# A change to a kernel

A Trainium2 kernel in raw Bass. Each change is traced through the code before it is run; then its result is given, and at the end why.

## The inputs

From the reference program:

~~~python
kernel_name = 'mk_xattn_seq_d4_seqx_r4_2c7aa2'
~~~

The reference program's inputs, by name, type and shape:

~~~text
x: float32 [4, 1024, 256]
ctx_2048: float32 [4, 154, 512]
mask_S_fk1: float32 [1024]
mask_S_fk0: float32 [1024]
L0_xattn_Wq: float32 [256, 1024]
L0_xattn_Wk: float32 [512, 1024]
L0_xattn_Wv: float32 [512, 1024]
L0_xattn_Wo: float32 [1024, 256]
L0_xattn_bo: float32 [256]
L0_xattn_token_indices_A: int32 [2]
L0_xattn_token_indices_B: int32 [2]
L1_xattn_wq: float32 [256, 256]
L1_xattn_wk: float32 [512, 64]
L1_xattn_wv: float32 [512, 64]
L1_xattn_wo: float32 [256, 256]
L1_xattn_norm_w: float32 [256]
L2_xattn_Wq: float32 [256, 1024]
L2_xattn_Wk: float32 [512, 1024]
L2_xattn_Wv: float32 [512, 1024]
L2_xattn_Wo: float32 [1024, 256]
L2_xattn_bo: float32 [256]
L2_xattn_token_indices_A: int32 [2]
L2_xattn_token_indices_B: int32 [2]
L3_xattn_wq: float32 [256, 256]
L3_xattn_wk: float32 [512, 64]
L3_xattn_wv: float32 [512, 64]
L3_xattn_wo: float32 [256, 256]
L3_xattn_norm_w: float32 [256]
~~~

## The kernel

This version passes the check below. Parts that the changes do not touch are left out, as marked.

~~~python
from contextlib import ExitStack
import concourse.bass as bass
from concourse import mybir
F32 = mybir.dt.float32
F32R = mybir.dt.float32r
BF16 = mybir.dt.bfloat16
I32 = mybir.dt.int32
ALU = mybir.AluOpType
ACT = mybir.ActivationFunctionType
AX_X = mybir.AxisListType.X
P = 128
B, S, C = 4, 1024, 256
KEYS, CT = 154, 512
REST = KEYS - P
H = 16
DW, DN = 64, 16
KVN = 4
TOK = 512
KC, KCT = C // P, CT // P
ALLK = B * KEYS
WI = H * DW
# ... lines 22 to 25 left out
def split3(lhs_hi, lhs_lo, rhs_hi, rhs_lo):
    return ((lhs_hi, rhs_hi), (lhs_hi, rhs_lo), (lhs_lo, rhs_hi))
def scratch_tensors(nc):
    def d(name, shape, dt):
        return nc.dram_tensor("scratch_" + name, shape, dt).ap()
    return dict(
        stream=d("stream", (B, 2, P, KC, TOK), F32),
        maskrows=d("maskrows", (2, 6, TOK), BF16),
        keyrows=d("keyrows", (2, 6, KEYS), BF16),
        wq_hi=d("wq_hi", (2, P, KC, WI), F32), wq_lo=d("wq_lo", (2, P, KC, WI), F32),
        wo_hi=d("wo_hi", (2, P, H // 2, C), F32), wo_lo=d("wo_lo", (2, P, H // 2, C), F32),
        nq_hi=d("nq_hi", (2, P, KC, C), F32), nq_lo=d("nq_lo", (2, P, KC, C), F32),
        no_hi=d("no_hi", (2, P, KC, C), F32), no_lo=d("no_lo", (2, P, KC, C), F32),
        wk_hi=d("wk_hi", (2, P, H // 2, ALLK), F32), wk_rest=d("wk_rest", (2, P, H // 2, B * REST), F32),
        wk_lob=d("wk_lob", (2, P, H // 2, ALLK), BF16), wk_hib=d("wk_hib", (2, P, H // 2, ALLK), BF16),
        nk_hi=d("nk_hi", (2, KVN * DN, ALLK), F32),
# ... lines 42 to 48 stand in the diff
    with ctx:
        def sb(name, shape, dt=F32):
            return ctx.enter_context(nc.sbuf_tensor(name, shape, dt))
        def sem(name):
            return ctx.enter_context(nc.semaphore(name))
        ident = sb("p_ident", [P, P])
        tokens_in = sb("p_tokens_in", [P, 2, 4, C])
        tokens_t = sb("p_tokens_t", [P, 2, KC, TOK])
# ... lines 57 to 59 left out
        SETS, OUTS = 4, 4
        raw = sb("p_raw", [P, SETS * 2048])
        hi = sb("p_hi", [P, SETS * 2048], F32R)
        lo = sb("p_lo", [P, SETS * 2048], F32R)
        normw = sb("p_normw", [P, KC])
        kout_hi = sb("p_kout_hi", [P, OUTS, ALLK], F32R)
        kout_hib = sb("p_kout_hib", [P, OUTS, ALLK], BF16)
        kout_lob = sb("p_kout_lob", [P, OUTS, ALLK], BF16)
        vout = sb("p_vout", [P, OUTS, 512])
        nvout = sb("p_nvout", [P, OUTS, KVN, 32])
# ... lines 70 to 78 left out
        ps = ctx.enter_context(nc.psum_tensor("p_ps", [P, 8, 512], F32))
# ... lines 80 to 95 left out
        s_st = [sem(f"p_product_stored{i}") for i in range(OUTS)]
# ... lines 97 to 100 left out
        s_pool = sem("p_pool_chain")
        block = ctx.enter_context(nc.Block())
        NX = 2 * B
        def weight_pieces(p):
            wq, wk, wv, wo = ins[f"L{2 * p}_xattn_Wq"], ins[f"L{2 * p}_xattn_Wk"], ins[f"L{2 * p}_xattn_Wv"], ins[f"L{2 * p}_xattn_Wo"]
            nq, nk, nv, no = (ins[f"L{2 * p + 1}_xattn_{w}"] for w in ("wq", "wk", "wv", "wo"))
# ... lines 107 to 121 left out
        for i, (p, name, src, st) in enumerate(pieces):
# ... lines 123 to 140 left out
        def store_job(sp, n):
# ... lines 142 to 144 left out
            if kind in ("k", "nk"):
                m = P if kind == "k" else KVN * DN
                for name, buf in (("hi", kout_hi), ("hib", kout_hib), ("lob", kout_lob)):
                    to = dr["wk_" + name][p, :, what, :] if kind == "k" else dr["nk_" + name][p]
                    of = buf[0:m, n % OUTS, :]
                    sp.dma_start(to, of.bitcast(F32) if name == "hi" else of).then_inc(stored, 32 if (kind, name) == ("nk", "lob") else 16)
                if kind == "k":
                    sp.dma_start(dr["wk_rest"][p, :, what, :], vout[:, n % OUTS, 0:B * REST]).then_inc(stored, 16)
            elif kind == "v":
# ... lines 154 to 156 left out
                sp.dma_start(to, vout[0:P if t < B else B * REST, n % OUTS, :]).then_inc(stored, 64)
            else:
                to = dr["nv"][p, what] if what < B else dr["nv_rest"][p]
                sp.dma_start(to, nvout[0:P if what < B else B * REST, n % OUTS]).then_inc(stored, 64)
        rows_ready = []
        @block.vector
        def _(dve):
            for k in range(KCT):
                dve.wait_ge(s_ct, k + 1)
                for half, (a, z) in enumerate(((0, 512), (512, ALLK))):
                    bank = (k % 2) * 2 + half
                    nc.vector.tensor_copy(ctx_hi[:, k, a:z], ps[:, bank, 0:z - a]).then_inc(s_cs, 1)
                dve.wait_ge(s_cs, 4 * k + 2)
                for half, (a, z) in enumerate(((0, 512), (512, ALLK))):
                    bank = (k % 2) * 2 + half
                    nc.vector.tensor_tensor(ctx_lo[:, k, a:z], ps[:, bank, 0:z - a], ctx_hi[:, k, a:z], ALU.subtract).then_inc(s_cs, 1)
# ... lines 173 to 183 left out
            def make_mask_values():
                dve.wait_ge(s_small, 16 * 6)
                link(nc.vector.tensor_scalar(mtmp[:], mrow[:], -1.0, 1.0, ALU.mult, ALU.add))
                link(nc.vector.tensor_scalar(mrow[:], mtmp[:], -SUPPRESS * DW ** 0.5, None, ALU.mult))
# ... lines 188 to 191 left out
            def make_key_numbers():
# ... lines 193 to 195 left out
                link(nc.vector.tensor_scalar(idxf[:, 1, :], idxf[:, 0, :], 0.0, float(KEYS), ALU.is_lt, ALU.mult))
                link(nc.vector.tensor_tensor(idxf[:, 2, :], idxf[:, 0, :], idxf[:, 1, :], ALU.add))
            def make_key_rows(p):
# ... lines 199 to 202 left out
                link(nc.vector.tensor_scalar(onehot[:, 4, :], onehot[:, 2, :], -1.0, 1.0, ALU.mult, ALU.add))
                link(nc.vector.tensor_tensor(onehot[:, 1, :], onehot[:, 0, :], onehot[:, 4, :], ALU.mult))
                for r in range(6):
                    link(nc.vector.tensor_copy(keyrow[:, p, r, :], onehot[:, 1 if r < 3 else 2, :]))
            def take_product(n, i, kind, what):
                dve.wait_ge(s_mm, n + 1)
                if n >= OUTS:
                    dve.wait_ge(s_st[n % OUTS], 64 * (n // OUTS))
                bank = 2 * (n % 3)
                if kind in ("k", "nk"):
                    m = P if kind == "k" else KVN * DN
                    parts = [(ps[0:m, bank + half, 0:z - a], a, z) for half, (a, z) in enumerate(((0, 512), (512, ALLK)))]
                    for src, a, z in parts:
                        nc.vector.tensor_copy(kout_hi[0:m, n % OUTS, a:z], src)
                        last = nc.vector.tensor_copy(kout_hib[0:m, n % OUTS, a:z], src)
                    link(last)
                    if kind == "k":
                        nc.vector.tensor_copy(vout[:, n % OUTS, 0:B * REST], ps[:, bank + 1, 0:B * REST])
                    for src, a, z in parts:
                        last = nc.vector.tensor_tensor(kout_lob[0:m, n % OUTS, a:z], src, kout_hi[0:m, n % OUTS, a:z], ALU.subtract)
                elif kind == "v":
                    m = P if what[1] < B else B * REST
                    last = nc.vector.tensor_copy(vout[0:m, n % OUTS, :], ps[0:m, bank, :])
# ... lines 226 to 232 stand in the diff
                    take_stream(i)
                for n, job in enumerate(jobs):
                    if job[0] == i:
                        take_product(n, *job)
# ... lines 237 to 246 left out
        def _(sp):
            def load_piece(i):
                if i >= SETS:
                    sp.wait_ge(s_lo, i - SETS + 1)
                p, name, src, st = pieces[i]
                sp.dma_start(view(raw, i), src).then_inc(s_w[i % SETS], 16)
# ... lines 253 to 256 left out
            with nc.allow_non_contiguous_dma(reason="columns of norm weights"):
# ... lines 258 to 272 left out
                for p in range(2):
                    for a, name in enumerate("AB"):
                        at = 4 * p + 2 * a
                        sp.dma_start(idx[:, at:at + 2], ins[f"L{2 * p}_xattn_token_indices_{name}"].rearrange("(a n) -> a n", a=1)).then_inc(s_small, 16)
# ... lines 277 to 288 left out
                for t in range(2):
                    sp.dma_start(dr["maskrows"][t:t + 1].rearrange("o (a r) n -> o a r n", a=2),
                                 mpart[:, :, :, t * TOK:(t + 1) * TOK]).then_inc(s_rowst, 16)
# ... lines 292 to 295 left out
                for h in range(OUTS):
                    sp.wait_ge(s_st[h], 64 * len(range(h, len(jobs), OUTS)))
        @block.scalar
        def _(act):
            for i, (p, name, src, st) in enumerate(pieces):
                act.wait_ge(s_w[i % SETS], 16 * (i // SETS + 1))
                wait_piece_free(act, i)
                if name == "nq":
                    act.wait_ge(s_nw, 16 * (p + 1))
                    for k in range(KC):
                        nc.scalar.activation(view(raw, i)[:, k], view(raw, i)[:, k], ACT.Copy,
                                             scale=normw[:, k:k + 1]).then_inc(s_evh, 1)
                    act.wait_ge(s_evh, KC * (p + 1))
                nc.scalar.activation(view(hi, i), view(raw, i), ACT.Copy).then_inc(s_hi, 1)
                if st is not None:
                    act.wait_ge(s_lo, i + 1)
                    stored = s_wst[sum(not used(k) for k in range(i)) % 4]
                    act.dma_start(st[0], view(hi, i).bitcast(F32)).then_inc(stored, 16)
                    act.dma_start(st[1], view(lo, i).bitcast(F32)).then_inc(stored, 16)
            for k in range(4):
                act.wait_ge(s_wst[k], 32 * 2)
        @block.gpsimd
        def _(pool):
            nc.gpsimd.memset(ident[:], 0.0).then_inc(s_pool, 1)
# ... lines 320 to 329 stand in the diff
                wait_piece_free(pool, i)
                nc.gpsimd.tensor_tensor(view(lo, i), view(raw, i), view(hi, i), ALU.subtract).then_inc(s_lo, 1)
        @block.tensor
        def _(pe):
            pe.wait_ge(s_ident, 1)
            pe.wait_ge(s_c, 16 * (B + 1))
            for k in range(KCT):
                if k >= 1:
                    pe.wait_ge(s_cs, 4 * k)
                for t in range(5):
                    n = P if t < 4 else ALLK - 512
                    bank, col = (k % 2) * 2 + (t // 4), (t % 4) * P
                    last = nc.tensor.transpose(ps[:, bank, col:col + n], ctx_in[0:n, t, k * P:(k + 1) * P], ident[0:n, 0:n])
# ... lines 343 to 351 left out
            def make_product(n, i, kind, what):
# ... lines 353 to 355 left out
                bank = 2 * (n % 3)
                wh, wl = view(hi, i), view(lo, i)
                if kind in ("k", "nk"):
                    cols = slice((what % 4) * P, (what % 4) * P + P) if kind == "k" else slice(0, KVN * DN)
                    m = P if kind == "k" else KVN * DN
                    for half, (a, z) in enumerate(((0, 512), (512, ALLK))):
                        pairs = [q for k in range(KCT) for q in split3(wh[:, k, cols], wl[:, k, cols], ctx_hi[:, k, a:z], ctx_lo[:, k, a:z])]
                        for j, (l, r) in enumerate(pairs):
                            last = nc.tensor.matmul(ps[0:m, bank + half, 0:z - a], l, r, start=(j == 0), stop=(j == len(pairs) - 1))
                else:
                    t = what[1] if kind == "v" else what
                    n_cols = 512 if kind == "v" else KVN * DN
# ... lines 368 to 370 left out
                    pairs = [q for k in range(KCT) for q in split3(tok(ctx_hi, k), tok(ctx_lo, k), wh[:, k, :], wl[:, k, :])]
                    for j, (l, r) in enumerate(pairs):
                        last = nc.tensor.matmul(ps[0:m, bank, 0:n_cols], l, r, start=(j == 0), stop=(j == len(pairs) - 1))
# ... lines 374 to 390 left out
def block_of(n, j):
    return j ^ (n % 2)
# ... lines 393 to 398 left out
def chunk_tile(c, k):
    return first_tile(4 * c) + k
def place(tile):
    return tile % KEPT
# ... lines 403 to 456 left out
        what, n, k = (entry.split() + ["0"])[:3]
# ... lines 458 to 463 left out
    return n if what in CHUNK_KEYS else n // 4
# ... lines 465 to 468 left out
def back_chunk(w, c, back=1):
    for _ in range(back):
        c, w = (c - 1, w) if c else (3, w - 1)
        if c == 1 and not there(w, c):
            c = 0
    return w, c
# ... lines 475 to 486 left out
class Signal:
    def __init__(self, sem, kinds, times=1, only=range(STEPS)):
        self.sem, self.times = sem, times
        self.number, self.value, made = {}, {}, 0
        for r in ROUNDS:
            for what, n, k, turn in WINDOW:
                if what in kinds and n in only and present(r + turn, what, n):
                    made += times
                    self.value[(r + turn, what, n, k)] = made
        for what, n, k, turn in WINDOW:
            if what in kinds:
                self.number[(what, n, k)] = len(self.number)
    def after(self, w, *key):
        return self.value.get((w, *key), 0)
def wait(eng, sem, value):
    if value > 0:
        eng.wait_ge(sem, value)
GENERAL = [(*x, m) for x in WINDOW if x[0] in ("query", "max", "turn", "output", "square", "rate")
# ... lines 505 to 507 left out
def run_layers(nc, ins, dr):
    ctx = ExitStack()
    with ctx:
        def sb(name, shape, dt=F32):
            return ctx.enter_context(nc.sbuf_tensor(name, shape, dt))
        def sem(name):
            return ctx.enter_context(nc.semaphore(name))
        def signal(name, *kinds, times=1):
            return Signal(sem(name), kinds, times)
        x = sb("x", [P, 2, KC, TOK])
# ... lines 518 to 524 stand in the diff
        w_top, n_top = (sb(a + "_top", [P, H, KEYS], BF16) for a in "wn")
        w_rest, w_aux_rest = sb("w_rest", [P, H, 32]), sb("w_aux_rest", [P, H, 32], BF16)
        n_pair_rest, n_aux_rest = sb("n_pair_rest", [P, KVN, P], F32R), sb("n_aux_rest", [P, KVN, P], BF16)
        w_val, w_val_rest = sb("w_val", [P, WI]), sb("w_val_rest", [P, 4 * DW])
        n_val, n_val_rest = sb("n_val", [P, KVN, 32]), sb("n_val_rest", [P, KVN, 32])
        x_hi, x_lo = sb("x_hi", [P, KC, TOK], F32R), sb("x_lo", [P, KC, TOK], F32R)
        xn = sb("xn", [P, KC, TOK])
        q_pair = sb("q_pair", [P, 2, 4, TOK], F32R)
        q_aux = sb("q_aux", [P, 2, 2, 4, TOK], BF16)
        probs = sb("probs", [P, 4, TOK])
        probs_rest = sb("probs_rest", [P, 4, TOK])
# ... lines 536 to 542 stand in the diff
        ident, ident_bf, ones = sb("ident", [P, P]), sb("ident_bf", [P, P], BF16), sb("ones", [P, 1])
        sel, sel_rest = sb("sel", [P, 4, 32]), sb("sel_rest", [P, 4, 32])
        general = ctx.enter_context(nc.psum_tensor("general", [P, GB, 512], F32))
# ... lines 546 to 552 stand in the diff
        cleared = sem("cleared")
        rows_cleared = sem("rows_cleared")
        filled, rows_filled = sem("filled"), sem("rows_filled")
        ident_ready = sem("ident_ready")
        masks_loaded = sem("masks_loaded")
        wide_query_loaded, key_rows_loaded, wide_out_loaded = sem("wide_query_loaded"), sem("key_rows_loaded"), sem("wide_out_loaded")
        bias_loaded = sem("bias_loaded")
        narrow_query_loaded, narrow_out_loaded = sem("narrow_query_loaded"), sem("narrow_out_loaded")
# ... lines 561 to 568 stand in the diff
        act_split, act_query, act_exp = signal("act_split", "split", "rate"), signal("act_query", "query"), signal("act_exp", "rest", "score")
        act_turn, act_keep, act_norm = signal("act_turn", "turn"), signal("act_keep", "value"), signal("act_norm", "norm")
        act_square = signal("act_square", "squares")
        dve_aux, dve_query = signal("dve_aux", "query"), signal("dve_query", "query")
        act_sums = Signal(sem("act_sums"), ("sums",), only=(0, 2))
        dve_max, dve_invert = signal("dve_max", "max"), signal("dve_invert", "inverse")
# ... lines 575 to 580 stand in the diff
        block = ctx.enter_context(nc.Block())
        def each_batch(eng, do):
            for r in ROUNDS:
                for what, n, k, turn in WINDOW:
                    if what not in ("early", "nkeys", "wkeys") and present(r + turn, what, n):
# ... lines 586 to 588 left out
        def last_query(w, c):
            before_w, before = back_chunk(w, c)
            return (before_w, "query", 4 * before + 3, 1) if before % 2 == 0 else (before_w, "query", 4 * before + 2, 0)
# ... lines 592 to 594 left out
        def _(sp):
            def load_wide_query(p, at, to):
                for i, a in enumerate(("hi", "lo")):
                    sp.dma_start(wq[i][:, :, at:to].bitcast(F32), dr["wq_" + a][p, :, :, at:to]).then_inc(wide_query_loaded, 16)
            def load_key_rows(p):
                for par in range(2):
                    a = 64 * (1 - par)
                    def every(buf):
                        return buf[a:a + 6].rearrange("p (h two) k -> p h two k", two=2)[:, :, par, :]
                    rows = dr["keyrows"][p]
                    sp.dma_start(every(w_aux), rows[:, None, 0:P].to_broadcast([6, 8, P])).then_inc(key_rows_loaded, 16)
                    sp.dma_start(every(w_top), rows[:, None, :].to_broadcast([6, 8, KEYS])).then_inc(key_rows_loaded, 16)
                for j in range(4):
                    a = 64 * (1 - j % 2)
                    rests = w_aux_rest[a:a + 6].rearrange("p (g j) k -> p g j k", j=4)
                    sp.dma_start(rests[:, :, j, 0:REST],
                                 dr["keyrows"][p][:, None, P:KEYS].to_broadcast([6, 4, REST])).then_inc(key_rows_loaded, 16)
# ... lines 612 to 614 left out
            def load_wide_out(p, at, to):
                for i, a in enumerate(("hi", "lo")):
                    sp.dma_start(wo[i][:, at:to].bitcast(F32), dr["wo_" + a][p, :, at:to]).then_inc(wide_out_loaded, 16)
            def load_narrow_query(p):
                for i, a in enumerate(("hi", "lo")):
                    sp.dma_start(nq[i][:].bitcast(F32), dr["nq_" + a][p]).then_inc(narrow_query_loaded, 16)
            def load_narrow_out(p):
                for i, a in enumerate(("hi", "lo")):
# ... lines 623 to 631 stand in the diff
                def go(dst, src, loaded=wkeys_loaded):
                    sp.dma_start(dst, src).then_inc(loaded, 16)
                def every(buf, par):
                    return buf.rearrange("p (h two) k -> p h two k", two=2)[:, :, par, :]
                if part == 0:
                    for par in range(2):
                        rows = slice(64 * par, 64 * par + 64)
                        main, rest = cols(dr["wk_hib"][p, rows], b)
                        go(every(w_top[rows], par)[:, :, 0:P], main, wtops_loaded)
                        go(every(w_top[rows], par)[:, :, P:KEYS], rest, wtops_loaded)
                elif part < 3:
                    par = part - 1
                    rows = slice(64 * par, 64 * par + 64)
                    main, _ = cols(dr["wk_hi"][p, rows], b)
                    rest = dr["wk_rest"][p, rows][..., bass.ds(b * REST, REST)]
                    for half in range(2):
                        to = slice(64 * half, 64 * half + 64)
                        go(every(w_pair[to], par).bitcast(F32), main)
                        go(every(w_rest[to], par)[:, :, 0:REST], rest)
                    main, _ = cols(dr["wk_lob"][p, rows], b)
                    go(every(w_aux[rows], par), main)
                else:
                    go(w_val[:], dr["wv"][p, bass.ds(b, 1)].rearrange("o p n -> p (o n)"))
                    for j in range(4):
                        dst = w_val_rest[32 * j:32 * j + REST].rearrange("p (g d) -> p g d", d=DW)
                        src = dr["wv_rest"][p, bass.ds(b * REST, REST)].rearrange("p (g j d) -> p g j d", j=4, d=DW)
                        go(dst, src[:, :, j, :])
            def load_narrow_keys(p, b, j):
                def go(dst, src):
                    sp.dma_start(dst, src).then_inc(nkeys_loaded, 16)
                def by_unit(src, w):
                    return src.rearrange("(u i) k -> i u k", i=DN)
                heads = lambda buf: buf.rearrange("p (u j) k -> p u j k", j=4)[:, :, j, :]
                main, rest = cols(dr["nk_hi"][p], b)
                for half in range(2):
                    to = slice(64 * half + DN * j, 64 * half + DN * j + DN)
                    go(heads(n_pair[to]).bitcast(F32), by_unit(main, P))
                    go(n_pair_rest[to, :, 32 * j:32 * j + REST].bitcast(F32), by_unit(rest, REST))
                lo, lo_rest = cols(dr["nk_lob"][p], b)
                hi, hi_rest = cols(dr["nk_hib"][p], b)
                for par in range(2):
                    to = slice(64 * par + DN * j, 64 * par + DN * j + DN)
                    odd = lambda ap: ap.rearrange("p (v two) k -> p v two k", two=2)[:, :, par, :]
                    go(odd(heads(n_aux[to])), odd(by_unit(lo, P)))
                    go(odd(n_aux_rest[to, :, 32 * j:32 * j + REST]), odd(by_unit(lo_rest, REST)))
                    go(odd(heads(n_top[to]))[:, :, 0:P], odd(by_unit(hi, P)))
                    go(odd(heads(n_top[to]))[:, :, P:KEYS], odd(by_unit(hi_rest, REST)))
                go(n_val_rest[32 * j:32 * j + REST], dr["nv_rest"][p, bass.ds(b * REST, REST)])
# ... lines 680 to 685 left out
            def load_masks():
                for t in range(2):
                    for par in range(2):
                        a = 64 * (1 - par)
                        sp.dma_start(q_aux[a:a + 6, t].rearrange("p s (j two) n -> p (s j) two n", two=2)[:, :, par, :],
                                     dr["maskrows"][t][:, None, :].to_broadcast([6, 4, TOK])).then_inc(masks_loaded, 16)
            def store_x(c, w, b):
                t = HALF[c]
                wait(sp, dve_output.sem, dve_output.after(w, "output", c, 1))
                sp.dma_start(dr["stream"][b, t], x[:, t]).then_inc(x_stored[t], 16)
                sp.wait_ge(x_stored[t], 16 * (w + 1 if c == 3 else w))
# ... lines 697 to 710 stand in the diff
                    if not present(w, what, c):
                        continue
                    b, p = w % B, w // B
# ... lines 714 to 734 stand in the diff
                        wait(sp, pool_scale.sem, pool_scale.after(w, what, c, k))
                        spread_inverses(c, k + 1)
                    elif (what, c, k) == ("output", 1, 1):
                        store_x(c, w, (w - 1) % B)
# ... lines 739 to 756 left out
                    elif what == "early" and (w, c) != (0, 0):
                        before_w, before = back_chunk(w, c)
                        key = ("split" if before % 2 == 0 else "rate", before, 0)
                        wait(sp, act_split.sem, act_split.after(before_w, *key))
                        wait(sp, pool_split.sem, pool_split.after(before_w, *key))
# ... lines 762 to 776 left out
            sp.wait_ge(rows_cleared, ROWS_CLEARED)
# ... lines 778 to 780 left out
            sp.wait_ge(cleared, CLEARED)
# ... lines 782 to 784 left out
            load_wide_out(0, 0, H // 2)
# ... lines 786 to 789 left out
            for part in range(KVN):
# ... lines 791 to 794 left out
        def _(act):
            def do(it, what, n, k):
# ... lines 797 to 800 left out
                elif what == "squares":
                    before_w, before = back_chunk(it, n)
                    wait(act, dve_output.sem, dve_output.after(source_window(it, n), "output", SOURCE[n], 3))
                    wait(act, act_split.sem, act_split.after(before_w, "split", before, 0))
                    wait(act, pool_split.sem, pool_split.after(before_w, "split", before, 0))
# ... lines 806 to 816 left out
                elif what in ("rest", "score"):
                    wait(act, pe_score.sem, pe_score.after(it, what, n, k))
                    number = pe_score.number[(what, n, k)]
                    before_w, before = back_step(it, n, 3 if what == "rest" else 1)
                    wait(act, pe_value.sem, pe_value.after(before_w, "value", before, 1))
                    if what == "rest":
                        dst = probs_rest[:, n % 4, :]
                    else:
                        dst = probs[:, k, :]
                    scale = (DW if wide(n) else DN) ** -0.5
                    nc.scalar.activation(dst, score_ps[:, number % 2, :], ACT.Exp, scale=scale).then_inc(act_exp.sem, 1)
                elif what == "turn":
                    if (it, n) == (0, 0):
                        wait(act, cleared, CLEARED)
# ... lines 831 to 833 left out
                    for j in units:
                        a = 64 * (1 - j % 2) + ROW_M
                        last = nc.scalar.activation(q_aux[a:a + 4, half_of(n), slot(n), j, :], ps[0:4].bitcast(BF16)[:, 0:TOK], ACT.Copy, scale=-1.0)
                    last.then_inc(act_turn.sem, 1)
                elif what == "value":
# ... lines 839 to 841 left out
                    for tile in (first_tile(n), first_tile(n) + 1) if wide(n) else (first_tile(n) - 1, first_tile(n)):
                        old, ago = (n // 4 - 2) % 4, int(n < 8)
                        i = (tile - chunk_tile(n // 4, 0)) // 2
                        wait(act, dve_low.sem, dve_low.after(it - ago, "low", old, i))
                        wait(act, act_norm.sem, act_norm.after(it - ago, "norm", old, i))
                        nc.scalar.activation(kept[:, place(tile), :], out_ps[:, tile % 2, :], ACT.Copy).then_inc(act_keep.sem, 1)
                elif what == "sums":
                    if n % 2 == 0:
                        wait(act, pe_value.sem, pe_value.after(it, "value", 4 * n + 3, 1))
                        wait(act, sums_stored.sem, sums_stored.after(it - (n == 0), what, 2 - n, 0))
                        nc.scalar.activation(wide_sums[:], sum_ps[:], ACT.Copy).then_inc(act_sums.sem, 1)
                elif what == "norm":
# ... lines 854 to 867 stand in the diff
            nc.gpsimd.affine_select(out=ident[:], in_=ident[:], compare_op=ALU.not_equal, fill=1.0, base=0,
                                    pattern=[[-1, P]], channel_multiplier=1).then_inc(ident_ready, 1)
            nc.gpsimd.memset(power[:], -0.5).then_inc(ident_ready, 1)
            pool.wait_ge(ident_ready, 3)
            nc.gpsimd.tensor_copy(ident_bf[:], ident[:]).then_inc(ident_ready, 1)
            pool.wait_ge(ident_ready, 4)
            def fill_rows():
                pool.wait_ge(rows_cleared, ROWS_CLEARED)
                wait(pool, pool_split.sem, pool_split.after(0, "split", 0, 0))
                done = [0]
                def diagonal(rows, pattern, first=0):
# ... lines 879 to 881 left out
                    nc.gpsimd.affine_select(out=rows, in_=rows, compare_op=ALU.not_equal, fill=1.0, base=-first,
# ... lines 883 to 895 left out
            def do(it, what, n, k):
                if what in ("split", "rate"):
                    wait(pool, act_split.sem, act_split.after(it, what, n, k))
                    nc.gpsimd.tensor_tensor(x_lo[:], xn[:], x_hi[:], ALU.subtract).then_inc(pool_split.sem, 1)
                    if (what, n, it) == ("split", 0, 0):
                        fill_rows()
                elif what == "square":
# ... lines 903 to 920 stand in the diff
            nc.vector.memset(ones[:], 1.0)
            for g in range(4):
                nc.vector.memset(sel[:, g, 8 * g:8 * g + 8], 1.0)
                for j in range(4):
                    last = nc.vector.memset(sel_rest[32 * j:32 * j + REST, g, 8 * g:8 * g + 8], 1.0)
            last.then_inc(filled, 1)
            def do(it, what, n, k):
# ... lines 928 to 936 left out
                elif what == "max":
                    wait(dve, pe_max.sem, pe_max.after(it, what, n, k))
                    if k == 0:
                        before_w, before = back_step(it, n, 2)
                        wait(dve, pe_turn.sem, pe_turn.after(before_w, "turn", before, 0))
                    sub, pair = k % 4, k // 4
                    src = bank_of((what, n, k, 0))[:, 0:2 * KEYS].rearrange("p (h k) -> p h k", h=2)
                    last = nc.vector.tensor_reduce(tops[:, n % 2, sub, 2 * pair:2 * pair + 2], src, AX_X, ALU.max)
                    last.then_inc(dve_max.sem, 1)
                elif what == "inverse":
                    wait(dve, sums_loaded.sem, sums_loaded.after(it, "sums", n, 0))
                    before_w, before = back_chunk(it, n)
                    wait(dve, inv_stored.sem, inv_stored.after(before_w, "inverse", before, 0))
# ... lines 950 to 956 stand in the diff
                elif what == "output":
                    t = HALF[n]
                    if (n, k) == (0, 0) and it in (0, B):
                        wait(dve, bias_loaded, 16 * (1 + it // B))
# ... lines 961 to 967 left out
                    for m in range(KC):
                        wait(dve, pe_output.sem, pe_output.after(it, what, n, k) - (KC - 1 - m))
                        dst, ps = x[:, t, m, :], bank_of((what, n, k, m))
                        if n % 2 == 0 and k == 0:
                            last = nc.vector.scalar_tensor_tensor(out=dst, in0=ps, scalar=bias[:, m:m + 1], in1=dst, op0=ALU.add, op1=ALU.add)
                        else:
                            last = nc.vector.tensor_tensor(dst, ps, dst, ALU.add)
                        last.then_inc(dve_output.sem, 1)
                elif what == "square":
                    wait(dve, pe_square.sem, pe_square.after(it, what, n, k))
                    last = nc.vector.tensor_scalar(meansq[:], bank_of((what, n, k, 0))[:, 0:4], 1.0 / C, EPS, ALU.mult, ALU.add)
                    last.then_inc(dve_square.sem, 1)
                elif what == "rate":
                    wait(dve, pe_rate.sem, pe_rate.after(it, what, n, k))
                    ps = bank_of((what, n, k, 0))
                    for m in range(KC):
                        last = nc.vector.tensor_tensor(xn[:, m, :], ps, x[:, HALF[n], m, :], ALU.mult)
# ... lines 985 to 987 left out
        def _(pe):
            pe.wait_ge(ident_ready, 4)
            pe.wait_ge(wide_query_loaded, WIDE_QUERY)
            def bank(it, use):
                at = [(*g[:3], g[4]) for g in GENERAL].index(use)
                turn, back = GENERAL[at][3], at - GB
# ... lines 994 to 1002 left out
                wait(pe, read.sem, read.after(w, what, n, k) - (read.times - 1 - m if what == "output" else 0))
                return general[:, BANK[use], :]
            def do(it, what, n, k):
                if what == "query":
# ... lines 1007 to 1015 left out
                    ps = bank(it, (what, n, k, 0))
                    w, at = (wq, 2 * (n % 4) + k) if wide(n) else (nq, (n % 4) // 2)
                    at = slice(at * P, at * P + P)
                    pairs = [q for c in range(KC) for q in split3(w[0][:, c, at], w[1][:, c, at], x_hi[:, c, :], x_lo[:, c, :])]
# ... lines 1020 to 1048 left out
                elif what in ("rest", "score"):
# ... lines 1050 to 1061 left out
                    if what == "rest" and wide(n):
                        for j in range(4):
                            nc.tensor.matmul(ps[32 * j:32 * j + 32], w_rest[:, 4 * g + j], q_pair[:, s, j, :].bitcast(F32),
# ... lines 1065 to 1068 left out
                    else:
                        h, unit = 4 * g + k, k if wide(n) else n % 2
                        if what == "rest":
                            keys = (n_pair_rest[:, g], n_aux_rest[:, g])
                        else:
                            keys = (w_pair[:, h], w_aux[:, h]) if wide(n) else (n_pair[:, h], n_aux[:, h])
# ... lines 1075 to 1077 left out
                elif what == "value":
# ... lines 1079 to 1082 left out
                    if n in (0, 8) and k == 0:
                        wait(pe, act_sums.sem, act_sums.after(it - (n == 0), "sums", 2 - n // 4, 0))
                    rest = probs_rest[:, n % 4, :]
                    if wide(n):
# ... lines 1087 to 1090 left out
                        if k == 1:
                            for j in range(4):
                                nc.tensor.matmul(sum_ps[SUMS[j]], sel[:, g, :], probs[:, j, :],
                                                 start=(g == 0), stop=False, skip_group_check=True)
                            for side in range(2):
                                for j in range(4):
                                    rows, at = slice(32 * j, 32 * j + REST), 64 * (j % 2) + 32 * side
                                    cols = slice(g * DW + 32 * side, g * DW + 32 * side + 32)
                                    nc.tensor.matmul(out_ps[at:at + 32, j // 2, :], w_val_rest[rows, cols], rest[rows],
                                                     start=False, stop=True, skip_group_check=True)
                            for j in range(4):
                                rows = slice(32 * j, 32 * j + REST)
                                last = nc.tensor.matmul(sum_ps[SUMS[j]], sel_rest[rows, g, :], rest[rows],
                                                        start=False, stop=(g == 3), skip_group_check=True)
                    else:
                        out = out_ps[:, tile % 2, :]
                        for j in range(4):
                            at = 32 * block_of(n, j)
                            last = nc.tensor.matmul(out[at:at + 32], n_val[:, g, :], probs[:, j, :],
                                                    start=True, stop=False, skip_group_check=True)
                        if n % 2:
                            for step in (n - 1, n):
                                for j in range(4):
                                    rows, at = slice(32 * j, 32 * j + REST), 32 * block_of(step, j)
                                    last = nc.tensor.matmul(out_ps[at:at + 32, first_tile(step) % 2, :], n_val_rest[rows, step % 4, :],
                                                            probs_rest[rows, step % 4, :], start=False, stop=True, skip_group_check=True)
                    last.then_inc(pe_value.sem, 1)
                elif what == "output":
# ... lines 1119 to 1122 left out
                    if (n, k) == (3, 0) and it in (0, B):
                        wait(pe, narrow_out_loaded, NARROW_OUT * (1 + it // B))
                    wait(pe, dve_low.sem, dve_low.after(it, "low", n, k))
                    w = wo if n % 2 == 0 else no
# ... lines 1127 to 1133 stand in the diff
                elif what == "square":
                    wait(pe, act_square.sem, act_square.after(it, "squares", n, k))
                    ps = bank(it, (what, n, k, 0))
                    for sub in range(4):
# ... lines 1138 to 1141 left out
                elif what == "rate":
                    wait(pe, pool_rate.sem, pool_rate.after(it, "square", n, k))
                    ps = bank(it, (what, n, k, 0))
                    for sub in range(4):
                        last = nc.tensor.transpose(ps[:, sub * P:(sub + 1) * P], rate[:, sub:sub + 1].to_broadcast([P, P]), ident[:])
# ... lines 1147 to 1150 left out
def store_outputs(nc, dr, out):
    ctx = ExitStack()
    with ctx:
        def sem(name):
            return ctx.enter_context(nc.semaphore(name))
        ident = ctx.enter_context(nc.sbuf_tensor("o_ident", [P, P], F32))
        xt = ctx.enter_context(nc.sbuf_tensor("o_xt", [P, 2 * B, KC, TOK], F32))
        tokens = ctx.enter_context(nc.sbuf_tensor("o_tokens", [P, 2 * B, 4, C], F32))
        ps = ctx.enter_context(nc.psum_tensor("o_ps", [P, 8, 512], F32))
# ... lines 1160 to 1180 left out
        def _(pe):
            pe.wait_ge(ident_ready, 2)
            for i in range(2 * B):
# ... lines 1184 to 1187 left out
                for t in range(4):
                    for k in range(KC):
                        col = (t % 2) * C + k * P
# ... lines 1191 to 1207 left out
    dr = scratch_tensors(nc)
# ... lines 1209 to 1211 left out
def kernel(**inputs):
# ... lines 1213 to 1218 left out
    for name in _INS:
        a = _np.ascontiguousarray(inputs[name])
        arrays[f"in_{name}_dram"] = a
        ins[name] = nc.dram_tensor(f"in_{name}_dram", a.shape, _mybir.dt.from_np(a.dtype), kind="ExternalInput").ap()
# ... lines 1223 to 1226 left out
~~~

## The check

Each version is built for the chip and then run in the instruction-level simulator with its race detector on. The run must end, and the outputs must be finite and agree with the reference within bounds. A version can fail by a data race, a semaphore race, a deadlock, NaN or inf, wrong values, a read of memory that it has not written, or a refusal by the build. The simulator fills memory that was never written with NaN and refuses most reads of bytes that still belong to an earlier tile. The race detector takes semaphore waits and drains, with what follows from them, as order. Queue order serves between TensorE's matmuls and transposes, except in the row-tile case below; on another engine it does not order a compute instruction's write after an earlier compute instruction's read, whatever the distance. It also counts as data races, when nothing orders them, two engines on one PSUM bank and 32-partition quadrant, reads included; two matmuls from different row tiles of one tiling mode into one bank and quadrant; and two Pool instructions in which different Q7 cores both read or both write the same 16 partitions, the cores being counted from each operand's start partition. A wait on an engine's compute instruction covers its earlier compute instructions. Most reads of SBUF or PSUM bytes last written under another tensor's name are refused, padding included.

## Change 1, to the kernel above

~~~diff
--- before.py
+++ after.py
@@ -42,7 +42,7 @@
         nk_lob=d("nk_lob", (2, KVN * DN, ALLK), BF16), nk_hib=d("nk_hib", (2, KVN * DN, ALLK), BF16),
         wv=d("wv", (2, B, P, WI), F32), wv_rest=d("wv_rest", (2, B * REST, WI), F32),
         nv=d("nv", (2, B, P, KVN, 32), F32), nv_rest=d("nv_rest", (2, B * REST, KVN, 32), F32),
-        sums=d("sums", (H, TOK), F32), inverses=d("inverses", (H, TOK), F32),
+        sums=d("sums", (H, TOK), F32), inverses=d("inverses", (2, H, TOK), F32),
     )
 def prepare(nc, ins, dr):
     ctx = ExitStack()
@@ -226,7 +226,10 @@
                 else:
                     dve.wait_ge(s_ones, 1)
                     m = P if what < B else B * REST
-                    last = nc.vector.tensor_copy(nvout[0:m, n % OUTS, :, 0:DN], ps[0:m, bank, 0:KVN * DN].rearrange("p (g d) -> p g d", g=KVN))
+                    src = ps[0:m, bank, 0:KVN * DN].rearrange("p (v g d) -> p v g d", g=2, d=DN)
+                    dst = nvout[0:m, n % OUTS].rearrange("p (v g) d -> p v g d", g=2)
+                    for g in range(2):
+                        last = nc.vector.tensor_copy(dst[:, :, g, g * DN:g * DN + DN], src[:, :, g, :])
                 last.then_inc(s_ev, 1)
             for i in range(len(pieces)):
                 if i < NX:
@@ -320,10 +323,7 @@
             pool.wait_ge(s_pool, 1)
             nc.gpsimd.affine_select(out=ident[:], in_=ident[:], compare_op=ALU.not_equal, fill=1.0, base=0,
                                     pattern=[[-1, P]], channel_multiplier=1).then_inc(s_ident, 1)
-            nc.gpsimd.memset(nvout[:], 0.0).then_inc(s_pool, 1)
-            pool.wait_ge(s_pool, 2)
-            for u in range(KVN):
-                nc.gpsimd.memset(nvout[:, :, u, DN:], 1.0)
+            nc.gpsimd.memset(nvout[:], 1.0)
             nc.gpsimd.iota(keyno[:], pattern=[[1, KEYS]], base=0, channel_multiplier=0).then_inc(s_ones, 1)
             for i, (p, name, src, st) in enumerate(pieces):
                 pool.wait_ge(s_hi, i + 1)
@@ -518,7 +518,7 @@
         wq = [sb(f"wq_{a}", [P, KC, WI], F32R) for a in ("hi", "lo")]
         wo = [sb(f"wo_{a}", [P, H // 2, C], F32R) for a in ("hi", "lo")]
         nq = [sb(f"nq_{a}", [P, KC, C], F32R) for a in ("hi", "lo")]
-        no = [sb(f"no_{a}", [P, KVN, C], F32R) for a in ("hi", "lo")]
+        no = [sb(f"no_{a}", [P, KVN // 2, C], F32R) for a in ("hi", "lo")]
         bias = sb("bias", [P, KC])
         w_pair, n_pair = (sb(a + "_pair", [P, H, P], F32R) for a in "wn")
         w_aux, n_aux = (sb(a + "_aux", [P, H, P], BF16) for a in "wn")
@@ -536,7 +536,7 @@
         kept = sb("kept", [P, KEPT, TOK])
         wide_sums = sb("wide_sums", [P, TOK])
         spread_sums, inv = sb("spread_sums", [P, TOK // 8]), sb("inv", [P, TOK // 8])
-        inv_b = sb("inv_b", [P, 2, TOK])
+        inv_b, inv_n = sb("inv_b", [P, 2, TOK]), sb("inv_n", [P, 2, TOK])
         a_hi, a_lo = sb("a_hi", [P, 2, TOK], F32R), sb("a_lo", [P, 2, TOK], F32R)
         tops = sb("tops", [P, 2, 4, 4], BF16)
         meansq, rate, power = sb("meansq", [P, 4]), sb("rate", [P, 4]), sb("power", [P, 4])
@@ -546,7 +546,7 @@
         score_ps = ctx.enter_context(nc.psum_tensor("score_ps", [P, 2, 512], F32))
         out_ps = ctx.enter_context(nc.psum_tensor("out_ps", [P, 2, 512], F32))
         sum_ps = ctx.enter_context(nc.psum_tensor("sum_ps", [P, 512], F32))
-        ROWS_CLEARED, CLEARED = 6, 10
+        ROWS_CLEARED, CLEARED = 6, 9
         WIDE_QUERY, KEY_ROWS, WIDE_OUT = 16 * 2, 16 * 8, 16 * 2
         NARROW_QUERY, NARROW_OUT = 16 * 2, 16 * 16
         WTOPS, WKEYS, NKEYS = 16 * 4, 16 * 15, 16 * 53
@@ -561,8 +561,9 @@
         wtops_loaded, wkeys_loaded, nkeys_loaded = sem("wtops_loaded"), sem("wkeys_loaded"), sem("nkeys_loaded")
         early_loaded = signal("early_loaded", "split", times=16)
         x_loaded, x_stored = [sem(f"x_loaded{t}") for t in range(2)], [sem(f"x_stored{t}") for t in range(2)]
-        sums_stored, sums_loaded = signal("sums_stored", "sums", times=16), signal("sums_loaded", "sums", times=16)
-        inv_stored, inv_loaded = signal("inv_stored", "inverse", times=16), signal("inv_loaded", "scale", times=64)
+        sums_stored, sums_loaded = signal("sums_stored", "sums", times=32), signal("sums_loaded", "sums", times=16)
+        inv_stored = signal("inv_stored", "inverse", times=16)
+        inv_loaded = [Signal(sem("wide_inv_loaded"), ("scale",), 32, (0, 2)), Signal(sem("narrow_inv_loaded"), ("scale",), 16 * 8, (1, 3))]
         pe_query, pe_max, pe_turn = signal("pe_query", "query"), signal("pe_max", "max"), signal("pe_turn", "turn")
         pe_score, pe_value = signal("pe_score", "rest", "score"), signal("pe_value", "value")
         pe_output, pe_square, pe_rate = signal("pe_output", "output", times=KC), signal("pe_square", "square"), signal("pe_rate", "rate")
@@ -575,6 +576,7 @@
         dve_output = signal("dve_output", "output", times=KC)
         dve_square, dve_rate = signal("dve_square", "square"), signal("dve_rate", "rate")
         pool_split, pool_rate = signal("pool_split", "split", "rate"), signal("pool_rate", "square")
+        pool_parts = Signal(sem("pool_parts"), ("scale",), only=(1, 3))
         pool_scale, dve_low = signal("pool_scale", "scale"), signal("dve_low", "low")
         reader = {"query": dve_query, "max": dve_max, "turn": act_turn, "output": dve_output,
                   "square": dve_square, "rate": dve_rate}
@@ -623,9 +625,8 @@
                     for j in range(4):
                         src = dr["no_" + a][p].rearrange("(v j i) k n -> v j i k n", j=4, i=DN)
                         for v in range(2):
-                            at = 32 * block_of(v, j)
-                            dst = no[i][at:at + DN].rearrange("p (k v) n -> p k v n", v=2)
-                            sp.dma_start(dst[:, :, v, :].bitcast(F32), src[v, j]).then_inc(narrow_out_loaded, 16)
+                            at = 32 * block_of(v, j) + DN * v
+                            sp.dma_start(no[i][at:at + DN].bitcast(F32), src[v, j]).then_inc(narrow_out_loaded, 16)
             def cols(src, b):
                 return src[..., bass.ds(b * P, P)], src[..., bass.ds(b * REST + B * P, REST)]
             def load_wide_keys(p, b, part):
@@ -697,14 +698,17 @@
             def by_part(rows):
                 return rows.rearrange("r (a n) -> (r a) n", n=TOK // 8)
             def spread_inverses(c, batch):
-                for h in range(2 if c % 2 == 0 else 4):
+                rows = dr["inverses"][c % 2]
+                for h in range(2):
                     if c % 2 == 0:
                         dst = inv_b[64 * h:64 * h + 64, :, :]
-                        src = dr["inverses"].rearrange("(h i g) n -> g h i n", h=2, i=2)[batch:batch + 1, 1 - h]
+                        src = rows.rearrange("(h i g) n -> g h i n", h=2, i=2)[batch:batch + 1, 1 - h]
+                        sp.dma_start(dst, src.to_broadcast([64, 2, TOK])).then_inc(inv_loaded[0].sem, 16)
                     else:
-                        dst = inv_b[32 * h:32 * h + 32, :, :]
-                        src = dr["inverses"].rearrange("(j g) n -> j g n", g=4)[h:h + 1, 2 * batch:2 * batch + 2]
-                    sp.dma_start(dst, src.to_broadcast([dst.shape[0], 2, TOK])).then_inc(inv_loaded.sem, 32 if c % 2 == 0 else 16)
+                        for j in range(4):
+                            at = 32 * j + DN * h
+                            src = rows[4 * j + 2 * batch + h:4 * j + 2 * batch + h + 1]
+                            sp.dma_start(inv_n[at:at + DN, h, :], src.to_broadcast([DN, TOK])).then_inc(inv_loaded[1].sem, 16)
             def one_round(r):
                 for what, c, k, turn in WINDOW:
                     w = r + turn
@@ -714,21 +718,22 @@
                     if what == "sums":
                         if c % 2 == 0:
                             wait(sp, act_sums.sem, act_sums.after(w, what, c, 0))
-                            sp.dma_start(dr["sums"], wide_sums[0:P:8]).then_inc(sums_stored.sem, 16)
+                            sp.dma_start(dr["sums"], wide_sums[0:P:8]).then_inc(sums_stored.sem, 32)
                         else:
                             wait(sp, act_keep.sem, act_keep.after(w, "value", 4 * c + 3, 1))
                             at = place(chunk_tile(c, 0))
-                            sp.dma_start(dr["sums"].rearrange("(j g) n -> j g n", g=4),
-                                         kept[DN:P:32, at:at + 4, :]).then_inc(sums_stored.sem, 16)
+                            for v in range(2):
+                                sp.dma_start(dr["sums"].rearrange("(j g v) n -> j g v n", g=2, v=2)[:, :, v, :],
+                                             kept[DN * (1 - v):P:32, at + v:at + 4:2, :]).then_inc(sums_stored.sem, 16)
                         before_w, before = back_chunk(w, c)
                         wait(sp, dve_invert.sem, dve_invert.after(before_w, "inverse", before, 0))
                         wait(sp, sums_stored.sem, sums_stored.after(w, what, c, 0))
                         sp.dma_start(spread_sums[:], by_part(dr["sums"])).then_inc(sums_loaded.sem, 16)
                     elif what == "inverse":
                         wait(sp, dve_invert.sem, dve_invert.after(w, what, c, 0))
-                        before_w, before = back_chunk(w, c)
+                        before_w, before = (w, c - 2) if c > 1 else (w - 1, c + 2)
                         wait(sp, pool_scale.sem, pool_scale.after(before_w, "scale", before, OUT_BATCHES[before] - 1))
-                        sp.dma_start(by_part(dr["inverses"]), inv[:]).then_inc(inv_stored.sem, 16)
+                        sp.dma_start(by_part(dr["inverses"][c % 2]), inv[:]).then_inc(inv_stored.sem, 16)
                         wait(sp, inv_stored.sem, inv_stored.after(w, what, c, 0))
                         spread_inverses(c, 0)
                     elif what == "scale" and k + 1 < OUT_BATCHES[c]:
@@ -854,14 +859,14 @@
                     wait(act, pool_scale.sem, pool_scale.after(it, "scale", n, k))
                     before_w, before = (it, n) if k else back_chunk(it, n)
                     wait(act, pe_output.sem, pe_output.after(before_w, "output", before, (k or OUT_BATCHES[before]) - 1))
-                    for i in range(2):
+                    for i in range(1 + (n + 1) % 2):
                         tile = chunk_tile(n, 2 * k + i)
                         last = nc.scalar.activation(a_hi[:, i, :], kept[:, place(tile), :], ACT.Copy)
                     last.then_inc(act_norm.sem, 1)
             each_batch(act, do)
         @block.gpsimd
         def _(pool):
-            for buf in (w_pair, n_pair, w_rest, n_pair_rest, no[0]):
+            for buf in (w_pair, n_pair, w_rest, n_pair_rest, inv_n):
                 nc.gpsimd.memset(buf[:].bitcast(F32), 0.0).then_inc(cleared, 1)
             nc.gpsimd.memset(ident[:], 0.0).then_inc(ident_ready, 1)
             pool.wait_ge(ident_ready, 1)
@@ -903,18 +908,22 @@
                     wait(pool, dve_square.sem, dve_square.after(it, what, n, k))
                     nc.gpsimd.tensor_tensor(rate[:], meansq[:], power[:], ALU.pow).then_inc(pool_rate.sem, 1)
                 elif what == "scale":
-                    wait(pool, inv_loaded.sem, inv_loaded.after(it, what, n, k))
+                    wait(pool, inv_loaded[n % 2].sem, inv_loaded[n % 2].after(it, what, n, k))
                     wait(pool, act_keep.sem, act_keep.after(it, *tile_key(chunk_tile(n, 2 * k + 1))))
+                    tiles = [kept[:, place(chunk_tile(n, 2 * k + i)), :] for i in range(2)]
                     for i in range(2):
-                        tile = kept[:, place(chunk_tile(n, 2 * k + i)), :]
-                        last = nc.gpsimd.tensor_tensor(tile, tile, inv_b[:, i, :], ALU.mult)
+                        last = nc.gpsimd.tensor_tensor(tiles[i], tiles[i], (inv_b, inv_n)[n % 2][:, i, :], ALU.mult)
+                    if n % 2:
+                        last.then_inc(pool_parts.sem, 1)
+                        wait(pool, pool_parts.sem, pool_parts.after(it, "scale", n, k))
+                        last = nc.gpsimd.tensor_tensor(tiles[0], tiles[0], tiles[1], ALU.add)
                     last.then_inc(pool_scale.sem, 1)
             each_batch(pool, do)
         @block.vector
         def _(dve):
             for buf in (w_top, q_aux, w_aux, w_aux_rest, n_aux, n_aux_rest):
                 nc.vector.memset(buf[:].bitcast(F32), 0.0).then_inc(rows_cleared, 1)
-            for buf in (n_top, n_val_rest, sel, sel_rest, no[1]):
+            for buf in (n_top, n_val_rest, sel, sel_rest):
                 nc.vector.memset(buf[:].bitcast(F32), 0.0).then_inc(cleared, 1)
             dve.wait_ge(rows_cleared, ROWS_CLEARED)
             dve.wait_ge(cleared, CLEARED)
@@ -950,7 +959,7 @@
                     nc.vector.reciprocal(inv[:], spread_sums[:]).then_inc(dve_invert.sem, 1)
                 elif what == "low":
                     wait(dve, act_norm.sem, act_norm.after(it, "norm", n, k))
-                    for i in range(2):
+                    for i in range(1 + (n + 1) % 2):
                         tile = chunk_tile(n, 2 * k + i)
                         last = nc.vector.tensor_tensor(a_lo[:, i, :], kept[:, place(tile), :], a_hi[:, i, :], ALU.subtract)
                     last.then_inc(dve_low.sem, 1)
@@ -1127,7 +1136,8 @@
                     for m in range(KC):
                         ps = bank(it, (what, n, k, m))
                         rows = slice(m * P, m * P + P)
-                        pairs = [q for i in range(2) for q in split3(w[0][:, 2 * k + i, rows], w[1][:, 2 * k + i, rows], a_hi[:, i, :], a_lo[:, i, :])]
+                        tiles = [(2 * k + i, i) for i in range(2)] if n % 2 == 0 else [(k, 0)]
+                        pairs = [q for at, i in tiles for q in split3(w[0][:, at, rows], w[1][:, at, rows], a_hi[:, i, :], a_lo[:, i, :])]
                         for i, (l, r) in enumerate(pairs):
                             last = nc.tensor.matmul(ps, l, r, start=(i == 0), stop=(i == len(pairs) - 1))
                         last.then_inc(pe_output.sem, 1)
~~~

### Trace

1. Hunks in diff order.
 - Scratch `inverses` becomes `(2, H, TOK)`.
 - `take_product` writes narrow values into `nvout` with two copies, at column `g * DN`.
 - Pool's zero memset, its `s_pool` wait and four memsets become one memset of `nvout` to 1.0.
 - `no` shrinks to `[P, KVN // 2, C]`, and `inv_n` is added.
 - `CLEARED` goes from 10 to 9.
 - `sums_stored` counts 32, `inv_loaded` splits by parity, and `pool_parts` is new.
 - `load_narrow_out` targets `32 * block_of(v, j) + DN * v`.
 - `spread_inverses`, the `sums` store and the `inverse` wait are rewritten.
 - `norm`, `low` and `output` use one tile on odd chunks.
 - The clearing lists change: `inv_n` enters, both `no` leave.
 - Pool `scale` adds the two tiles of a narrow batch.

2. `nvout`. With `(v g)` and g=2 the unit is u = 2v+g. Units 0 and 2 get values in columns 0:16, and units 1 and 3 in 16:32. `src` is `[m, 2, 16]` and `dst[:, :, g, g*DN:g*DN+DN]` is `[m, 2, 16]`, read from the same unit. The rest stays 1.0, so even units carry ones in 16:32 and odd units in 0:16. Are the ones in place before the copies? The memset precedes the `iota` that raises `s_ones`, and the vector engine waits `s_ones` 1; a wait on that instruction covers the earlier memset. Reuse of a slot (`n % OUTS`) could corrupt the ones only if some job overwrote those columns. Within `nvout`, the copy for any job touches the same column halves, so they survive. The second copy carries `s_ev` and covers the first. The removed wait `pool.wait_ge(s_pool, 2)` guarded only the zero-then-one overlap, which is gone, and its increment went with it.

3. Layout in PSUM and `kept`. The matmul `out[at:at + 32]` with `n_val[:, g, :]` puts the 32 columns on block b = j ^ (n%2). Even unit: values on 32b..+15, sums on 32b+16..+31. Odd unit: sums on 32b..+15, values above. `n_val_rest` has the same column layout through `nv_rest`.

4. The sums store. v=0 reads `kept[16:128:32, at:at+4:2]`, partitions 16, 48, 80, 112, tiles at and at+2. v=1 reads `kept[0:128:32, at+1:at+4:2]`, partitions 0, 32, 64, 96, tiles at+1 and at+3. Both are `[4, 2, 512]`; the DRAM side is row 4j+2g+v, also `[4, 2, 512]`. All 16 rows are written, each from a sum row. Increments: 16+16 = 32 on odd chunks, 32 once on even ones, against `times=32`. Two DMAs share the semaphore, but the printed waits ask for the full 32 of the chunk, which agrees with the Trainium skill's DMA rule that only the full count means the data landed.

5. Spreading. Narrow batch k: row `4*j + 2*batch + h` goes to `inv_n[32j+16h : +16, h, :]`. For k=1, j=3, h=1 the row is 15 and the partitions 112..127, the value rows of tile 3. Shapes `[16, 512]` from `[1, 512]` broadcast. Count: 2 × 4 × 16 = 128 = `16 * 8`. Wide: two DMAs of 16 give 32, and `only` is `(0, 2)`. Pool picks `inv_loaded[n % 2]`, so the counters match their chunks.

6. Who writes the other half of `inv_n`? Pool memsets all of it to zero with `cleared`. Pool makes 5 increments (`w_pair, n_pair, w_rest, n_pair_rest, inv_n`), the vector engine 4 (`n_top, n_val_rest, sel, sel_rest`): 9, equal to `CLEARED`. Does a DMA into `inv_n` meet the memset? The queue passes `sp.wait_ge(cleared, CLEARED)` before the rounds, and Pool's reads follow `inv_loaded`. Closed both for order and for uninitialised rows.

7. `no` without a memset. v=0 covers 32·block..+15 for all four blocks, v=1 covers 32·block+16..+31, so all 128 partitions are written, each `[16, 2, 256]` from `src[v, j]` `[i, k, n]`. 2 × 4 × 2 = 16 DMAs give 256 = `NARROW_OUT`. Channel k·128 + v·64 + j·16 + i is unit 2k+v, head j, so column index k of `no` pairs with batch k.

8. Pool scale on odd chunks. tile0 × `inv_n[:, 0]` keeps rows 32b..+15; tile1 × `inv_n[:, 1]` keeps 32b+16..+31; the others become finite × 0 = 0. The sum rows are sums of exponentials whose reciprocals are also used, so inf × 0 would need a prior failure. The add puts unit 2k low and unit 2k+1 high, at blocks j and j ^ 1, exactly the rows of `no`. Is the add ordered after both multiplies? The second multiply raises `pool_parts`, the wait takes its value for `(it, n, k)`, `only=(1, 3)` and times 1, and it covers the first multiply. `last` is then rebound, so `pool_scale` is raised once, by the add.

9. `norm` and `low`: `1 + (n + 1) % 2` is 2 for n = 0, 2 and 1 for n = 1, 3. `output` takes `(k, 0)` on odd chunks: three pairs, `start` at 0 and `stop` at 2. `a_hi[:, 1]` is neither written nor read there. Can ACT overwrite `kept` tile 1 too early, now that norm and low skip it? The value copy waits `act_norm` of the old chunk, batch i, which itself followed `pool_scale`, raised by the add. The read is covered.

10. The weakened wait. `inverse` now waits for `scale` of chunk c-2. For c=2 it is (w, 0), c=3 (w, 1), c=0 (w-1, 2), c=1 (w-1, 3). Every one shares c's parity. An absent key gives 0, correct when no earlier use exists; at (0, 3) with chunk 1 absent nothing used parity 1 before. What can chunk c-1 still be doing? Reading the other `inverses` half and the other of `inv_b`/`inv_n`. The half rewritten here was last read by spreads whose completion Pool awaited before that `pool_scale`. `inv` itself is guarded by the vector engine's wait on `inv_stored` of the previous chunk, unchanged.

11. Within a chunk, `spread_inverses(c, k + 1)` still follows `pool_scale(w, c, k)`, which covers the multiplies reading `inv_n`. A further increment of `inv_loaded[1]` cannot come before Pool has passed the earlier wait. `sums_stored` to `sums_loaded` to `inverse` to `inv_loaded` also orders both `kept` reads of step 4 before Pool's in-place multiply. The order of WINDOW entries is left out, but the new wait mostly names earlier work than the old one, so it likely adds no cycle.

12. Space: `inv_n` adds 4096 bytes per partition, and two `no` tensors give back 2 × 2048. Net zero. New Pool operands are all SBUF F32, and DMA partition movement is through dim 0 only.

13. No fault stands. The riskiest new access is the parity-split reuse of `inv_n` and `dr["inverses"]` under the looser wait, closed by `pool_scale.after(before_w, "scale", before, OUT_BATCHES[before] - 1)` with same-parity `before`. Next is the in-place add, closed by `pool_parts`. The residue of doubt lies in the omitted window table and its helpers. The forecast is a pass.

Verdict before the run: it passes the check (chance of passing: 89 in 100).

### Result

The version passed the check.

## Why change 1 passed

A near version failed with a semaphore race:

~~~text
SemaphoreRace: SP (I-2135) increments semaphore 156:inv_loaded from 1792 to 1808 and is not ordered after Pool (I-7612)'s wait for it >= 1792, which can be met by SP (I-2108) (incremented it to 1728), SP (I-2109) (incremented it to 1792) and also by SP (I-2108) (incremented it to 1728), SP (I-2109) (incremented it to 1792) and this update: on hardware the wait may pass after either.
~~~

From that version to this one:

~~~diff
--- before.py
+++ after.py
@@ -563,5 +563,6 @@
         x_loaded, x_stored = [sem(f"x_loaded{t}") for t in range(2)], [sem(f"x_stored{t}") for t in range(2)]
         sums_stored, sums_loaded = signal("sums_stored", "sums", times=32), signal("sums_loaded", "sums", times=16)
-        inv_stored, inv_loaded = signal("inv_stored", "inverse", times=16), signal("inv_loaded", "scale", times=128)
+        inv_stored = signal("inv_stored", "inverse", times=16)
+        inv_loaded = [Signal(sem("wide_inv_loaded"), ("scale",), 32, (0, 2)), Signal(sem("narrow_inv_loaded"), ("scale",), 16 * 8, (1, 3))]
         pe_query, pe_max, pe_turn = signal("pe_query", "query"), signal("pe_max", "max"), signal("pe_turn", "turn")
         pe_score, pe_value = signal("pe_score", "rest", "score"), signal("pe_value", "value")
@@ -703,10 +704,10 @@
                         dst = inv_b[64 * h:64 * h + 64, :, :]
                         src = rows.rearrange("(h i g) n -> g h i n", h=2, i=2)[batch:batch + 1, 1 - h]
-                        sp.dma_start(dst, src.to_broadcast([64, 2, TOK])).then_inc(inv_loaded.sem, 64)
+                        sp.dma_start(dst, src.to_broadcast([64, 2, TOK])).then_inc(inv_loaded[0].sem, 16)
                     else:
                         for j in range(4):
                             at = 32 * j + DN * h
                             src = rows[4 * j + 2 * batch + h:4 * j + 2 * batch + h + 1]
-                            sp.dma_start(inv_n[at:at + DN, h, :], src.to_broadcast([DN, TOK])).then_inc(inv_loaded.sem, 16)
+                            sp.dma_start(inv_n[at:at + DN, h, :], src.to_broadcast([DN, TOK])).then_inc(inv_loaded[1].sem, 16)
             def one_round(r):
                 for what, c, k, turn in WINDOW:
@@ -908,5 +909,5 @@
                     nc.gpsimd.tensor_tensor(rate[:], meansq[:], power[:], ALU.pow).then_inc(pool_rate.sem, 1)
                 elif what == "scale":
-                    wait(pool, inv_loaded.sem, inv_loaded.after(it, what, n, k))
+                    wait(pool, inv_loaded[n % 2].sem, inv_loaded[n % 2].after(it, what, n, k))
                     wait(pool, act_keep.sem, act_keep.after(it, *tile_key(chunk_tile(n, 2 * k + 1))))
                     tiles = [kept[:, place(chunk_tile(n, 2 * k + i)), :] for i in range(2)]
~~~

The change lets SP run further ahead. Before an `inverse` it now waits for `pool_scale` of `(w, c - 2) if c > 1 else (w - 1, c + 2)`, the previous chunk of the same parity, so Pool may still be short of its `scale` wait for the chunk between.

Buffers allow that: `dr["inverses"][c % 2]` and the pair `inv_b`, `inv_n` keep the parities apart. Here the semaphore is split too. The near version kept one `inv_loaded` with `times=128`. Two SP increments of 64 took it to 1728 and 1792, and Pool waited for 1792. SP's next increment, 1792 to 1808, is a step of 16, which only the narrow branch makes; likely it is the next chunk's first narrow spread. Nothing ordered it after Pool's wait, nor after the increments that the wait counted.

Here wide spreads raise `inv_loaded[0]` (2 x 16 = 32) and narrow ones `inv_loaded[1]` (8 x 16 = 128), and Pool waits on `inv_loaded[n % 2]`. The next increment of either comes after SP's wait for a same-parity `pool_scale`, which Pool raises only after passing its own wait. Inside a chunk, `pool_scale.after(w, what, c, k)` does the same before `spread_inverses(c, k + 1)`.

The deciding rule: an increment that nothing orders before a wait, and that could also meet it, must be ordered after that wait or after the increments that the wait counted.

The trace in hindsight. The forecast was right. Step 10 decided it by showing that the looser wait always names a same-parity chunk; steps 5 and 11 add the 32 and 128 counts and the order within a chunk. The trace weighed the wait mainly as a buffer hazard. It never said that one shared counter would race across neighbouring chunks, which is what the near run shows.

Step 6, on SP passing `cleared` before the rounds, step 10, on chunk 1 being absent only at the start, and step 11, on adding no cycle, rested partly on left-out lines. The pass settles these for the simulator; a chip run is not run.

To carry over. When a producer's wait is loosened so that it may run ahead by one chunk, check the completion semaphore as well as the buffers: each further increment must still be ordered after the consumer's earlier wait on that same semaphore, or after the increments that this wait counted.
